# A change to a kernel

A Trainium2 kernel in raw Bass. Each change is traced through the code before it is run; then its result is given, and at the end why.

## The inputs

From the reference program:

~~~python
kernel_name = 'mk_adaln_d2_jaxref_r8_8f4403'
~~~

The reference program's inputs, by name, type and shape:

~~~text
L0_attn_x: float32 [2, 1024, 128]
L0_attn_w_qkv: float32 [384, 128]
L0_attn_w_proj: float32 [128, 128]
L0_attn_b_proj: float32 [128]
L0_attn_lambda_q1: float32 [4]
L0_attn_lambda_k1: float32 [4]
L0_attn_lambda_q2: float32 [4]
L0_attn_lambda_k2: float32 [4]
L0_attn_sub_norm_w: float32 [8]
L0_ffn_Wqkv: float32 [6, 128, 3072]
L0_ffn_q_scale: float32 [6, 64]
L0_ffn_k_scale: float32 [6, 64]
L0_ffn_Wo: float32 [6, 1024, 128]
L0_ffn_ln_g: float32 [6, 128]
L0_ffn_ln_b: float32 [6, 128]
L0_ffn_W1: float32 [6, 128, 682]
L0_ffn_b1: float32 [6, 682]
L0_ffn_W2: float32 [6, 341, 128]
L0_ffn_b2: float32 [6, 128]
L0_c: float32 [2, 128]
L0_wmod: float32 [128, 768]
L1_attn_Wq: float32 [128, 1024]
L1_attn_Wk: float32 [128, 1024]
L1_attn_Wv: float32 [128, 1024]
L1_attn_Wo: float32 [1024, 128]
L1_attn_bo: float32 [128]
L1_ffn_router_indices: int32 [256, 2]
L1_ffn_routing_weights: float32 [256, 8]
L1_ffn_gate_up_proj: float32 [8, 128, 256]
L1_ffn_gate_up_proj_bias: float32 [8, 256]
L1_ffn_down_proj: float32 [8, 128, 128]
L1_ffn_down_proj_bias: float32 [8, 128]
L1_c: float32 [2, 128]
L1_wmod: float32 [128, 768]
~~~

## The kernel

This version passes the check below. Parts that the changes do not touch are left out, as marked.

~~~python
from contextlib import ExitStack
import numpy as np
import concourse.bass as bass
from concourse import mybir
ALU = mybir.AluOpType
ACT = mybir.ActivationFunctionType
AX = mybir.AxisListType
F32 = mybir.dt.float32
BF16 = mybir.dt.bfloat16
I32 = mybir.dt.int32
ds = bass.ds
P = 128
D = 128
BATCHES, N = 2, 1024
TILES_PER_BATCH = N // P
TILES = BATCHES * TILES_PER_BATCH
STATE = BATCHES * (N + 1) + 1
DEPTH = 6
HEADS_B, DH, W = 16, 64, 32
INNER = HEADS_B * DH
MLP = int(D * 4 * 2 / 3)
CHUNKS = ((0, 128), (128, 128), (256, MLP - 256))
QK_SCALE = 8.0
NORM_FLOOR = 1e-12
GROUP = 512
GROUPS = BATCHES * N // GROUP
HEADS_A, HD_A = 16, 4
VD_A = 2 * HD_A
MAPS = BATCHES * HEADS_A * 2
SCALE_A = HD_A ** -0.5
LAMBDA_INIT = 0.8 - 0.6
EPS_A = 1e-5
SHRINK = 2.0 ** -10
CLIP_A = 2.0 ** 66
OVERFLOW_A = 2.0 ** 128 * SHRINK ** 2 / VD_A
TERMS = 6
TERMS_Q = ("hi", "hi", "mid", "mid", "hi", "lo")
TERMS_K = ("hi", "mid", "hi", "mid", "lo", "hi")
RING = 4
PAIRS_A = MAPS // 2
HEADS_C = 16
FLOOR_C = 0.001
EXPERTS = 8
INTER = 128
ROUTED = 256
TOP_K = 2
LIMIT = 7.0
ALPHA = 1.702
# ... lines 49 to 63 left out
def band_constants():
    a = (np.arange(P) % W)[:, None]
    k = np.arange(W)[None, :]
    before = np.where(k >= a, 0.0, -1e30)
    own = np.where(k <= a, 0.0, -1e30)
    band = np.repeat(np.concatenate([before, own], 1)[:, None, :], TILES, 1)
    for b in range(BATCHES):
        band[0:W, b * TILES_PER_BATCH, 0:W] = -1e30
    return np.ascontiguousarray(band.astype(np.float32))
def group_column(n):
    return (n // 2) * (N + 1) + 1 + (n % 2) * GROUP
def layer_norm(nc, tag, res, src, dst, scale, shift, groups, width, eps, update=None, staggered=False):
    mean_mat, ident = res["mean_mat"], res["ident"]
    chunks = width // P
    with nc.cleanup_on_exit(), ExitStack() as ctx:
        def sb(name, shape, dt=F32):
            return ctx.enter_context(nc.sbuf_tensor(tag + name, shape, dt))
        def sem(name):
            return nc.alloc_semaphore(tag + name)
# ... lines 83 to 87 left out
        ps_mean = [ctx.enter_context(nc.psum_tensor(tag + f"ps_mean{i}", [P, 512], F32)) for i in range(2)]
        ps_var = [ctx.enter_context(nc.psum_tensor(tag + f"ps_var{i}", [P, 512], F32)) for i in range(2)]
        ps_spread = [ctx.enter_context(nc.psum_tensor(tag + f"ps_spread{i}", [P, 512], F32)) for i in range(2)]
# ... lines 91 to 122 left out
        def _(act):
            for n in range(len(groups)):
                act.wait_ge(centred_ready, n + 1)
                if n >= 2:
                    act.wait_ge(var_ready, n - 1)
                act.activation(square[n % 2][:], centred[n % 2][:], ACT.Square).then_inc(square_ready, 1)
                act.wait_ge(var_ready, n + 1)
                act.activation(sd[n % 2][:], ps_var[n % 2][:, 0:chunks], ACT.Sqrt, bias=eps).then_inc(sd_ready, 1)
# ... lines 131 to 139 left out
            def centre(n):
                at = groups[n][0]
                dve.wait_ge(mean_ready, n + 1)
                if n >= 2:
                    dve.wait_ge(square_ready, n - 1)
                dve.tensor_tensor(centred[n % 2][:], src[:, at:at + width], ps_mean[n % 2][:, 0:width], ALU.subtract).then_inc(centred_ready, 1)
# ... lines 146 to 164 left out
STATE_GROUPS = [(group_column(n), n // 2) for n in range(GROUPS)]
def load_and_modulate(nc, res, x_in, consts_in, c_in, wmod_in):
    x, ident, mod = res["x"], res["ident"], res["mod"]
    with nc.cleanup_on_exit(), ExitStack() as ctx:
        def sb(name, shape, dt=F32):
            return ctx.enter_context(nc.sbuf_tensor("p_" + name, shape, dt))
        def sem(name):
            return nc.alloc_semaphore("p_" + name)
        tokens = sb("tokens", [P, TILES, D])
        band = sb("band", [P, TILES, 2 * W])
        c_cols = sb("c_cols", [P, 2, BATCHES])
        silu = sb("silu", [P, 2, BATCHES])
# ... lines 177 to 181 left out
        ps_x = [ctx.enter_context(nc.psum_tensor(f"p_ps_x{i}", [P, 512], F32)) for i in range(2)]
        ps_mod = ctx.enter_context(nc.psum_tensor("p_ps_mod", [P, 2, 6, BATCHES], F32))
# ... lines 184 to 195 left out
        def _(sp):
            sp.dma_start(ident[:], consts_in["ident"]).then_inc(ident_in, 16)
            sp.dma_start(tokens[:], x_in.rearrange("b (t p) d -> p (b t) d", p=P)).then_inc(x_loaded, 16)
            sp.dma_start(res["rope_base"][:], consts_in["rope"]).then_inc(consts_loaded, 16)
            sp.dma_start(band[:], consts_in["band"]).then_inc(consts_loaded, 16)
            sp.dma_start(res["causal"][:], consts_in["causal"]).then_inc(consts_loaded, 16)
            sp.dma_start(res["head_mean"][:], consts_in["head_mean"]).then_inc(consts_loaded, 16)
            sp.wait_ge(x_loaded, 16)
            sp.wait_ge(consts_loaded, 64)
        @block.gpsimd
        def _(pool):
            for t in (x, res["y"], res["z"]):
                pool.memset(t[:], 0.0).then_inc(set_up, 1)
            pool.memset(res["mean_mat"][:], 1.0 / D).then_inc(set_up, 1)
            pool.memset(res["eps"][:], 1e-5).then_inc(set_up, 1)
            pool.memset(res["inner_tile"][:], 1.0).then_inc(set_up, 1)
            pool.wait_ge(set_up, 6)
            for b in range(BATCHES):
                pool.memset(res["inner_tile"][:, b * TILES_PER_BATCH:b * TILES_PER_BATCH + 1], 0.0).then_inc(set_up, 1)
        @block.scalar
        def _(act):
            for i in range(2):
                for b in range(BATCHES):
                    act.dma_start(c_cols[:, i, b:b + 1], c_in[i][b].rearrange("(p o) -> p o", o=1)).then_inc(mod_loaded, 16)
                act.dma_start(wmod[i][:], wmod_in[i]).then_inc(mod_loaded, 16)
            act.wait_ge(mod_loaded, 96)
            act.activation(silu[:], c_cols[:], ACT.Silu).then_inc(silu_ready, 1)
# ... lines 223 to 238 left out
        def _(dve):
# ... lines 240 to 244 left out
            dve.wait_ge(consts_loaded, 64)
            dve.tensor_copy(res["band"][:], band[:]).then_inc(steps, 1)
            dve.tensor_copy(res["ident_b"][:], ident[:]).then_inc(steps, 1)
            dve.wait_ge(mod_ready, 1)
            dve.tensor_copy(raw[:], ps_mod[:]).then_inc(steps, 1)
# ... lines 250 to 261 left out
def project_maps(nc, res, h, ins):
    ident = res["ident"]
    terms_q, terms_k, v_aug = res["terms_q"], res["terms_k"], res["v_aug"]
    with nc.cleanup_on_exit(), ExitStack() as ctx:
        def sb(name, shape, dt=F32):
            return ctx.enter_context(nc.sbuf_tensor("q_" + name, shape, dt))
        def sem(name):
            return nc.alloc_semaphore("q_" + name)
# ... lines 270 to 278 left out
        ps_w = ctx.enter_context(nc.psum_tensor("q_ps_w", [P, 4, D], F32))
        ps_qk = [ctx.enter_context(nc.psum_tensor(f"q_ps_qk{i}", [P, GROUP], F32)) for i in range(2)]
        ps_v = [ctx.enter_context(nc.psum_tensor(f"q_ps_v{i}", [P, 4, D], F32)) for i in range(2)]
# ... lines 282 to 316 left out
        def _(pool):
            pool.memset(v_aug[:], 1.0).then_inc(ones_set, 1)
        @block.tensor
        def _(pe):
# ... lines 321 to 325 left out
            for i in range(2):
                for n in range(GROUPS):
                    G = i * GROUPS + n
# ... lines 329 to 378 left out
def join_maps(nc, res):
    x, joined, head_mean, ident = res["x"], res["joined"], res["head_mean"], res["ident"]
    with nc.cleanup_on_exit(), ExitStack() as ctx:
        def sb(name, shape, dt=F32):
            return ctx.enter_context(nc.sbuf_tensor("j_" + name, shape, dt))
        def sem(name):
            return nc.alloc_semaphore("j_" + name)
        CH = GROUP // P
# ... lines 387 to 398 left out
        ps_den = ctx.enter_context(nc.psum_tensor("j_ps_den", [P, 2, CH, HEADS_A], F32))
        ps_inv = ctx.enter_context(nc.psum_tensor("j_ps_inv", [P, 2, GROUP], F32))
        ps_ms = ctx.enter_context(nc.psum_tensor("j_ps_ms", [P, CH, HEADS_A], F32))
        ps_kept = ctx.enter_context(nc.psum_tensor("j_ps_kept", [P, GROUP], F32))
        ps_y = ctx.enter_context(nc.psum_tensor("j_ps_y", [P, GROUP], F32))
# ... lines 404 to 423 left out
        def _(pool):
            pool.memset(eps[:], EPS_A * SHRINK * SHRINK).then_inc(eps_set, 1)
        @block.vector
        def _(dve):
            def invert(n):
                dve.wait_ge(den_turned, n + 1)
                if n >= 2:
                    dve.wait_ge(inv_widened, n - 1)
                dve.reciprocal(inv[n % 2][:], ps_den[:]).then_inc(inv_ready, 1)
# ... lines 433 to 445 left out
            def keep(n):
                dve.wait_ge(rms_ready, n + 1)
                dve.reciprocal(inv_rms[n % 2][:], rms[n % 2][:]).then_inc(inv_rms_ready, 1)
                dve.wait_ge(inv_rms_ready, n + 1)
                if n >= 2:
                    dve.wait_ge(kept_spread, n - 1)
                dve.scalar_tensor_tensor(out=kept[n % 2][:], in0=ps_ms[:].unsqueeze(3).to_broadcast([P, CH, HEADS_A, VD_A]), scalar=OVERFLOW_A,
                                         in1=inv_rms[n % 2][:].unsqueeze(3).to_broadcast([P, CH, HEADS_A, VD_A]),
                                         op0=ALU.is_lt, op1=ALU.mult).then_inc(kept_ready, 1)
            def update(n):
                at = group_column(n)
                dve.wait_ge(gated_ready, n + 1)
                dve.tensor_tensor(x[:, at:at + GROUP], x[:, at:at + GROUP], gated[n % 2][:], ALU.add).then_inc(x_ready, 1)
            invert(0)
            for n in range(GROUPS):
                join(n)
                if n + 1 < GROUPS:
                    invert(n + 1)
                keep(n)
                dve.wait_ge(kept_spread, n + 1)
                if n >= 2:
                    dve.wait_ge(y_ready, n - 1)
                dve.tensor_tensor(normed[n % 2][:], diff[n % 2][:], ps_kept[:], ALU.mult).then_inc(normed_ready, 1)
                if n >= 1:
                    update(n - 1)
            update(GROUPS - 1)
        @block.scalar
        def _(act):
            def widen(n):
                act.wait_ge(inv_ready, n + 1)
                if n >= 2:
                    act.wait_ge(inv_spread, n - 1)
                act.activation(inv_wide[n % 2][:].rearrange("p s c h e -> p (s c h) e"),
                               inv[n % 2][:].rearrange("p s c h -> p (s c h)").unsqueeze(2).to_broadcast([P, 2 * CH * HEADS_A, VD_A]), ACT.Copy).then_inc(inv_widened, 1)
            act.wait_ge(eps_set, 1)
            widen(0)
            for n in range(GROUPS):
                b = n // 2
                act.wait_ge(clipped_ready, n + 1)
                if n >= 2:
                    act.wait_ge(ms_ready, n - 1)
                act.activation(square[n % 2][:], clipped[n % 2][:], ACT.Square, scale=SHRINK).then_inc(square_ready, 1)
                if n + 1 < GROUPS:
                    widen(n + 1)
                act.wait_ge(ms_ready, n + 1)
                if n >= 2:
                    act.wait_ge(inv_rms_ready, n - 1)
                act.activation(rms[n % 2][:], ps_ms[:], ACT.Sqrt, bias=eps[:, 0:1]).then_inc(rms_ready, 1)
                act.wait_ge(y_ready, n + 1)
                if n >= 2:
                    act.wait_ge(x_ready, n - 1)
                act.activation(gated[n % 2][:], ps_y[:], ACT.Identity, scale=res["mod"][:, 0, 2, b:b + 1], bias=res["gated_bias"][:, b:b + 1]).then_inc(gated_ready, 1)
        @block.tensor
        def _(pe):
            head_column = head_mean[:, ::VD_A]
            def denominators_of(n):
                b, lo = n // 2, (n % 2) * GROUP
                if n >= 1:
                    pe.wait_ge(inv_ready, n)
                for side in range(2):
                    for c in range(CH):
                        last_mm = pe.matmul(ps_den[:, side, c, :], joined[b][:, 1, side, lo + P * c:lo + P * c + P], head_column, start=True, stop=True)
                last_mm.then_inc(den_turned, 1)
                pe.wait_ge(inv_widened, n + 1)
                if n >= 1:
                    pe.wait_ge(mean_ready, n)
                for side in range(2):
                    for c in range(CH):
                        last_mm = pe.matmul(ps_inv[:, side, P * c:P * c + P], inv_wide[n % 2][:, side, c].rearrange("p h e -> p (h e)"),
                                            ident[:], start=True, stop=True)
                last_mm.then_inc(inv_spread, 1)
            denominators_of(0)
            for n in range(GROUPS):
                if n + 1 < GROUPS:
                    denominators_of(n + 1)
                pe.wait_ge(square_ready, n + 1)
                if n >= 1:
                    pe.wait_ge(kept_ready, n)
                for c in range(CH):
                    last_mm = pe.matmul(ps_ms[:, c, :], square[n % 2][:, P * c:P * c + P], head_column, start=True, stop=True)
                last_mm.then_inc(ms_ready, 1)
                pe.wait_ge(kept_ready, n + 1)
                if n >= 1:
                    pe.wait_ge(normed_ready, n)
                for c in range(CH):
                    last_mm = pe.matmul(ps_kept[:, P * c:P * c + P], kept[n % 2][:, c].rearrange("p h e -> p (h e)"),
                                        ident[:], start=True, stop=True)
                last_mm.then_inc(kept_spread, 1)
                pe.wait_ge(normed_ready, n + 1)
                if n >= 1:
                    pe.wait_ge(gated_ready, n)
                pe.matmul(ps_y[:], res["w_proj"][:], normed[n % 2][:], start=True, stop=True).then_inc(y_ready, 1)
def attention_maps(nc, res):
    terms_q, terms_k, v_aug, joined, ident = res["terms_q"], res["terms_k"], res["v_aug"], res["joined"], res["ident"]
    ident_b = res["ident_b"]
    with nc.cleanup_on_exit(), ExitStack() as ctx:
        def sb(name, shape, dt=F32):
            return ctx.enter_context(nc.sbuf_tensor("a_" + name, shape, dt))
        def pb(name, shape, dt=F32):
            return ctx.enter_context(nc.psum_tensor("a_" + name, shape, dt))
        def sem(name):
            return nc.alloc_semaphore("a_" + name)
        T8 = TILES_PER_BATCH
        ROWS = HD_A * TERMS
        UNITS = 2 * T8
        LEAD = 9
        HALVES = 4 * T8
        PARTS = 2 * T8
        SLOTS = 18
        EXPS = exp_of(HALVES * PAIRS_A - 1) + 1
        WARM = 24
        WARM_SLOTS = (8,)
        q_op = [sb(f"q_op{i}", [P, N], BF16) for i in range(RING)]
        k_op = [sb(f"k_op{i}", [P, N], BF16) for i in range(RING)]
        expT = sb("expT", [P, SLOTS * 512])
        minus_max = [sb(f"minus_max{i}", [P, 2, 2, T8]) for i in range(2)]
        max_hi = [sb(f"max_hi{i}", [P, 2, T8], BF16) for i in range(2)]
        max_rows = [sb(f"max_rows{i}", [4 * T8, P], BF16) for i in range(2)]
        outT = [sb(f"outT{i}", [P, 512]) for i in range(2)]
        ps_max = [pb(f"ps_max{i}", [P, N]) for i in range(2)]
        ps_scoresT = pb("ps_scoresT", [P, 3 * 512])
        ps_out = pb("ps_out", [P, 512])
        ps_row = ps_scoresT[0:4 * T8, 1024:1024 + P]
        ones_set = sem("ones_set")
        operands_in = [sem(f"operands_in{i}") for i in range(RING)]
        max_scores = sem("max_scores")
        max_taken = sem("max_taken")
        max_hi_ready = sem("max_hi_ready")
        max_lo_ready = sem("max_lo_ready")
        row_turned = sem("row_turned")
        row_held = sem("row_held")
        row_in = [sem(f"row_in{i}") for i in range(RING)]
        scoresT_ready = sem("scoresT_ready")
        exp_ready = sem("exp_ready")
        part_weighed = sem("part_weighed")
        out_held = sem("out_held")
        out_sent = [sem(f"out_sent{i}") for i in range(2)]
        def group(side, copy):
            return 32 * (2 * side + copy)
        def slot_of_unit(u):
            i = u - UNITS - LEAD
            return 4 * (i // 3) + 1 + i % 3
        turn_at = {}
        for p in range(1, PAIRS_A):
            turn_at[(slot_of_unit(UNITS * p + UNITS - 1) + 4) // 2 * 2 + 1] = p
        part_at, w = {}, 0
        for e in range(5, EXPS):
            if w < 3 * (e // 4) + e % 4 - 3 and not (e - 1 in part_at and w % PARTS == 0):
                part_at[e] = w
                w += 1
        left_over = range(w, PARTS * PAIRS_A)
        block = ctx.enter_context(nc.Block())
        @block.sync
        def _(sp):
            def operands(p):
                slot = p % RING
                for side in range(2):
                    for copy in range(2):
                        lo = group(side, copy)
                        sp.dma_start(q_op[slot][lo:lo + ROWS, :], terms_q[2 * p + side]).then_inc(operands_in[slot], 16)
                        sp.dma_start(k_op[slot][lo:lo + ROWS, :], terms_k[2 * p + side]).then_inc(operands_in[slot], 16)
            def rows(p):
                slot = p % RING
                sp.wait_ge(row_held, p + 1)
                for side in range(2):
                    for copy in range(2):
                        lo = group(side, copy) + ROWS
                        sp.dma_start(q_op[slot][lo:lo + 2, :], max_rows[p % 2][2 * T8 * side:2 * T8 * side + 2 * T8, :]).then_inc(row_in[slot], 16)
            def store(p):
                b, head = divmod(p, HEADS_A)
                at = VD_A * head
                sp.wait_ge(out_held, p + 1)
                for side in range(2):
                    for half in range(2):
                        for kind in range(2):
                            lo = group(side, half) + VD_A * kind
                            sp.dma_start(joined[b][at:at + VD_A, kind, side, 512 * half:512 * half + 512],
                                         outT[p % 2][lo:lo + VD_A, :]).then_inc(out_sent[p % 2], 16)
            for p in range(RING - 1):
                sp.wait_ge(ones_set, p + 1)
                operands(p)
            rows(0)
            for p in range(PAIRS_A):
                if p == 0:
                    sp.wait_ge(ones_set, RING)
                else:
                    sp.wait_ge(part_weighed, PARTS * p)
                if p + RING - 1 < PAIRS_A:
                    operands(p + RING - 1)
                if p + 1 < PAIRS_A:
                    rows(p + 1)
                if p >= 1:
                    store(p - 1)
            store(PAIRS_A - 1)
            for done in out_sent:
                sp.wait_ge(done, 128 * PAIRS_A // 2)
        @block.gpsimd
        def _(pool):
            for t in k_op:
                pool.memset(t[:], 1.0).then_inc(ones_set, 1)
            for p in range(PAIRS_A):
                pool.wait_ge(max_taken, UNITS * (p + 1))
                if p >= 2:
                    pool.wait_ge(max_lo_ready, p - 1)
                pool.tensor_copy(max_hi[p % 2][:], minus_max[p % 2][:, :, 0, :]).then_inc(max_hi_ready, 1)
                pool.wait_ge(max_hi_ready, p + 1)
                pool.tensor_tensor(minus_max[p % 2][:, :, 1, :], minus_max[p % 2][:, :, 0, :], max_hi[p % 2][:], ALU.subtract).then_inc(max_lo_ready, 1)
        @block.scalar
        def _(act):
            def row_copy(p):
                act.wait_ge(row_turned, p + 1)
                if p >= 2:
                    act.wait_ge(row_in[(p - 2) % RING], 64 * ((p - 2) // RING + 1))
                act.activation(max_rows[p % 2][:], ps_row, ACT.Copy).then_inc(row_held, 1)
            def out_copy(p):
                act.wait_ge(part_weighed, PARTS * (p + 1))
                if p >= 2:
                    act.wait_ge(out_sent[p % 2], 128 * (p // 2))
                act.activation(outT[p % 2][:], ps_out[:], ACT.Copy).then_inc(out_held, 1)
            row_copy(0)
            for e in range(EXPS):
                first = 3 * (e // 2) + 2 * (e % 2)
                size = min(2 - e % 2, HALVES * PAIRS_A - first)
                end = first + size
                if e in turn_at:
                    row_copy(turn_at[e])
                act.wait_ge(scoresT_ready, end)
                if end > SLOTS:
                    act.wait_ge(part_weighed, 2 * ((end - 1 - SLOTS) // 4 + 1))
                to, at = 512 * (first % SLOTS), 512 * (first % 3)
                act.activation(expT[:, to:to + 512 * size], ps_scoresT[:, at:at + 512 * size], ACT.Exp, scale=SCALE_A).then_inc(exp_ready, 1)
                if e in part_at and part_at[e] % PARTS == PARTS - 1:
                    out_copy(part_at[e] // PARTS)
            out_copy(PAIRS_A - 1)
        @block.tensor
        def _(pe):
            def max_scores_of(u):
                p, qt, side = u // UNITS, u % UNITS // 2, u % 2
                slot = p % RING
                if u % UNITS == 0:
                    pe.wait_ge(operands_in[slot], 128 * (p // RING + 1))
                if u >= 2:
                    pe.wait_ge(max_taken, u - 1)
                for half in range(2):
                    lo = group(side, half)
                    last_mm = pe.matmul(ps_max[u % 2][:, 512 * half:512 * half + 512], q_op[slot][lo:lo + ROWS, P * qt:P * qt + P],
                                        k_op[slot][lo:lo + ROWS, 512 * half:512 * half + 512], start=True, stop=True)
                last_mm.then_inc(max_scores, 1)
            def turn_row(p):
                pe.wait_ge(max_lo_ready, p + 1)
                pe.transpose(ps_row, minus_max[p % 2][:].rearrange("p s k t -> p (s k t)"), ident[:]).then_inc(row_turned, 1)
            def scores(e):
                first = 3 * (e // 2) + 2 * (e % 2)
                for n in range(first, min(first + 2 - e % 2, HALVES * PAIRS_A)):
                    p, kt, side, half = n // HALVES, n % HALVES // 4, 1 - n % 4 // 2, n % 2
                    slot = p % RING
                    lo = group(side, half)
                    if n % HALVES == 0:
                        pe.wait_ge(row_in[slot], 64 * (p // RING + 1))
                    pe.matmul(ps_scoresT[:, 512 * (n % 3):512 * (n % 3) + 512], k_op[slot][lo:lo + ROWS + 2, P * kt:P * kt + P],
                              q_op[slot][lo:lo + ROWS + 2, 512 * half:512 * half + 512], start=True, stop=True).then_inc(scoresT_ready, 1)
            def weigh(w):
                p, kt, part = w // PARTS, w % PARTS // 2, w % 2
                b, head = divmod(p, HEADS_A)
                n = HALVES * p + 4 * kt
                if part == 0:
                    pe.wait_ge(exp_ready, exp_of(n + 3) + 1)
                if w % PARTS == 0 and p >= 1:
                    pe.wait_ge(out_held, p)
                for place, (side, half) in enumerate(((1, 0), (1, 1), (0, 0), (0, 1))):
                    lo = group(side, half)
                    at = 512 * ((n + place) % SLOTS) + 256 * part
                    last_mm = pe.matmul(ps_out[lo:lo + 32, 256 * part:256 * part + 256], v_aug[:, b * T8 + kt, head, :], expT[:, at:at + 256],
                                        start=(kt == 0 and part == 0), stop=(kt == T8 - 1), skip_group_check=True)
                last_mm.then_inc(part_weighed, 1)
            def warm():
                for _ in range(WARM):
                    pe.matmul(ps_scoresT[:, 0:512], ident_b[:], k_op[0][:, 0:512], start=True, stop=True)
            for u in range(UNITS + 2):
                max_scores_of(u)
            turn_row(0)
            for u in range(UNITS + 2, UNITS + LEAD):
                max_scores_of(u)
            pe.wait_ge(row_held, 1)
            u = UNITS + LEAD
            for e in range(EXPS):
                if e % 4 and u < UNITS * PAIRS_A:
                    max_scores_of(u)
                    u += 1
                if e >= 2:
                    pe.wait_ge(exp_ready, e - 1)
                if e in WARM_SLOTS:
                    warm()
                if e in turn_at:
                    turn_row(turn_at[e])
                    pe.wait_ge(row_held, turn_at[e] + 1)
                scores(e)
                if e in part_at:
                    weigh(part_at[e])
            for w in left_over:
                weigh(w)
        @block.vector
        def _(dve):
            for u in range(UNITS * PAIRS_A):
                p, qt, side = u // UNITS, u % UNITS // 2, u % 2
                dve.wait_ge(max_scores, u + 1)
                if u % UNITS == 0 and p >= 2:
                    dve.wait_ge(row_turned, p - 1)
                dve.tensor_reduce(minus_max[p % 2][:, side, 0, qt:qt + 1], ps_max[u % 2][:], AX.X, ALU.max, negate=True).then_inc(max_taken, 1)
def exp_of(n):
    return 2 * (n // 3) + (n % 3 == 2)
def local_blocks(nc, res, wts):
    y, z, ident, ident_b, mean_mat = res["y"], res["z"], res["ident"], res["ident_b"], res["mean_mat"]
    rope_base, band, inner_tile = res["rope_base"], res["band"], res["inner_tile"]
    PAIRS = HEADS_B // 2
    with nc.cleanup_on_exit(), ExitStack() as ctx:
        def sb(name, shape, dt=F32):
            return ctx.enter_context(nc.sbuf_tensor("b_" + name, shape, dt))
        def pb(name, shape, dt=F32):
            return ctx.enter_context(nc.psum_tensor("b_" + name, shape, dt))
        def sem(name):
            return nc.alloc_semaphore("b_" + name)
        w_qkv = sb("w_qkv", [P, 2 * 3 * INNER])
        w_o = sb("w_o", [P, PAIRS, D])
        w_1 = sb("w_1", [P, 2 * MLP])
        w_2 = sb("w_2", [P, 3, D])
        bias_1 = sb("bias_1", [P, 6])
        vecs = sb("vecs", [P, 3])
        head_scale = sb("head_scale", [P, 4, DH])
        rope = sb("rope", [P, 2 * 4 * TILES_PER_BATCH, DH])
        xs = [sb(f"xs{i}", [P, P]) for i in range(2)]
        square_q = sb("square_q", [P, INNER])
        square_k = sb("square_k", [P, INNER])
        rot_q = sb("rot_q", [P, HEADS_B, DH])
        rot_k = sb("rot_k", [P, HEADS_B, DH])
        turned_q = sb("turned_q", [P, HEADS_B, DH])
        turned_k = sb("turned_k", [P, HEADS_B, DH])
        norm2 = sb("norm2", [P, 2 * HEADS_B])
        unused = sb("unused", [P, 1])
        norm = sb("norm", [P, 2 * HEADS_B])
        floored = sb("floored", [P, 2 * HEADS_B])
        inv_norm = sb("inv_norm", [P, 2 * HEADS_B])
        qT = sb("qT", [P, PAIRS, P])
        kT = [sb(f"kT{i}", [P, PAIRS, 2, W + P]) for i in range(2)]
        v = [sb(f"v{i}", [P, INNER]) for i in range(2)]
        v_edge = [sb(f"v_edge{i}", [P, INNER]) for i in range(2)]
        probs = sb("probs", [P, HEADS_B, 2, W])
        row_max = sb("row_max", [P, HEADS_B])
        row_sum = sb("row_sum", [P, HEADS_B])
        inv_sum = sb("inv_sum", [P, HEADS_B])
        packed = sb("packed", [P, HEADS_B, W])
        probsT = sb("probsT", [P, HEADS_B, P])
        edgeT = sb("edgeT", [P, HEADS_B, W])
        ones = sb("ones", [P, HEADS_B])
        outT = sb("outT", [P, PAIRS, P])
        centred = sb("centred", [P, GROUP])
        square_z = sb("square_z", [P, GROUP])
        sd = sb("sd", [P, GROUP // P])
        inv_sd = sb("inv_sd", [P, GROUP // P])
        scaled = sb("scaled", [P, GROUP])
        xn = sb("xn", [P, 2, GROUP])
        gelu = sb("gelu", [P, 3, GROUP])
        gated = sb("gated", [P, 3, GROUP])
        psQ = pb("psQ", [P, INNER])
        psK = pb("psK", [P, INNER])
        psS = pb("psS", [P, INNER])
        psD = [pb(f"psD{i}", [P, 512]) for i in range(2)]
        ps_gate = [psQ[:, 0:512], psQ[:, 512:1024], psK[:, 0:512]]
        ps_up = [psK[:, 512:1024], psS[:, 0:512], psS[:, 512:1024]]
        ps_norm = [psS[:, 512:1024], psD[1][:]]
        ps_y = [psD[0][:], psK[:, 0:512]]
        zeroed = sem("zeroed")
        w_qkv_in = sem("w_qkv_in")
        w_o_in = sem("w_o_in")
        scales_in = sem("scales_in")
        w_mlp_in = sem("w_mlp_in")
        rope_ready = sem("rope_ready")
        xs_ready = sem("xs_ready")
        q_ready = sem("q_ready")
# ... lines 825 to 876 left out
        LAST = DEPTH - 1
        TABLES = 4 * T8
        def tile_at(b, s, lag):
            return (b * T8 + s - lag) % TILES if isinstance(s, int) else b * T8 + s - lag
        def column(t):
            return t * P + t // T8 + 1
        def first_half(l, b):
            return isinstance(l, int) and l == 0 and b == 0
# ... lines 885 to 912 left out
        def _(sp):
            def load_qkv(l, slot):
                at = slot * 3 * INNER
                sp.dma_start(w_qkv[:, ds(at, 3 * INNER)], wts["Wqkv"][ds(l, 1)].rearrange("o p n -> p (o n)")).then_inc(w_qkv_in, 16)
            def load_o(l):
                sp.dma_start(w_o[:], wts["Wo"][ds(l, 1)].rearrange("o (c p) n -> p (o c) n", p=P)).then_inc(w_o_in, 16)
            def load_scales(l):
                for i, name in ((0, "q_scale"), (2, "k_scale")):
                    row = wts[name][ds(l, 1)]
                    sp.dma_start(head_scale[:, i, :], row.to_broadcast([P, DH])).then_inc(scales_in, 16)
                    sp.dma_start(head_scale[:, i + 1, 0:DH // 2], row[:, DH // 2:DH].to_broadcast([P, DH // 2])).then_inc(scales_in, 16)
                    sp.dma_start(head_scale[:, i + 1, DH // 2:DH], row[:, 0:DH // 2].to_broadcast([P, DH // 2])).then_inc(scales_in, 16)
            def load_mlp(l):
                sp.dma_start(w_1[:], wts["W1"][ds(l, 1)].rearrange("o p n -> p (o n)")).then_inc(w_mlp_in, 16)
                w2 = wts["W2"][ds(l, 1)].rearrange("o m n -> (o m) n")
                for c, (lo, size) in enumerate(CHUNKS):
                    sp.dma_start(w_2[0:size, c, :], w2[lo:lo + size, :]).then_inc(w_mlp_in, 16)
                for half in range(2):
                    b1 = wts["b1"][ds(l, 1)].rearrange("o n -> (o n)")
                    for c, (lo, size) in enumerate(CHUNKS):
                        sp.dma_start(bias_1[0:size, 3 * half + c:3 * half + c + 1],
                                     b1[half * MLP + lo:half * MLP + lo + size].rearrange("(p o) -> p o", o=1)).then_inc(w_mlp_in, 16)
                for i, name in enumerate(("ln_g", "ln_b", "b2")):
                    sp.dma_start(vecs[:, i:i + 1], wts[name][ds(l, 1)].rearrange("o p -> p o")).then_inc(w_mlp_in, 16)
            def step(l, b, s, par, lags, ahead=None):
                if 0 in lags:
                    T = l * TILES + b * T8 + s
                    sp.wait_ge(v_held, 2 * T + 2)
                    sp.dma_start(v_edge[par][P - W:P, :], v[1 - par][P - W:P, :]).then_inc(v_edge_in, 16)
# ... lines 942 to 961 left out
        def _(pool):
# ... lines 963 to 974 left out
            def tokens_of(t, par):
                pool.tensor_copy(xs[par][:], y[:, ds(column(t), P)]).then_inc(xs_ready, 1)
            def tables(l):
                pool.wait_ge(scales_in, 16 * 6 * (l + 1))
                for i in range(4):
                    pool.tensor_tensor(rope[:, ds(l % 2 * TABLES + i * T8, T8), :], rope_base[:, i],
                                       head_scale[:, i:i + 1, :].to_broadcast([P, T8, DH]), ALU.mult).then_inc(rope_ready, 1)
            def middle(l, b):
                if b == 1 and not (isinstance(l, int) and l == LAST):
                    tables(l + 1)
            def step(l, b, s, par, lags, ahead=None):
                T = l * TILES + b * T8 + s
                def add(rot, turned, parts, added):
                    pool.wait_ge(parts, 2 * T + 2)
                    pool.tensor_tensor(turned[:], rot[:], turned[:], ALU.add).then_inc(added, 1)
                def unit(rot, turned, added, ready, used, lo):
                    pool.wait_ge(added, T + 1)
                    pool.wait_ge(inv_norm_ready, T + 1)
                    pool.wait_ge(used, 2 * T)
                    pool.tensor_tensor(rot[:], turned[:], inv_norm[:, lo:lo + HEADS_B].unsqueeze(2).to_broadcast([P, HEADS_B, DH]),
                                       ALU.mult).then_inc(ready, 1)
# ... lines 996 to 1031 left out
        def _(act):
            act.wait_ge(zeroed, 10)
            def norm_start(l, b, n):
                G = l * GROUPS + 2 * b + n
                act.wait_ge(centred_ready, G + 1)
                act.wait_ge(var_ready, G)
                act.activation(square_z[:], centred[:], ACT.Square).then_inc(square_z_ready, 1)
            def norm_end(l, b, n):
                G = l * GROUPS + 2 * b + n
                act.wait_ge(var_ready, G + 1)
                act.activation(sd[:], ps_norm[n][:, 0:4], ACT.Sqrt, bias=res["eps"][:, 0:1]).then_inc(sd_ready, 1)
                act.wait_ge(scaled_ready, G + 1)
                act.activation(xn[:, n, :], scaled[:], ACT.Identity, bias=vecs[:, 1:2]).then_inc(xn_ready, 1)
            def step(l, b, s, par, lags, ahead=None):
                T = l * TILES + b * T8 + s
# ... lines 1047 to 1077 left out
                def out_copy(half):
                    act.wait_ge(wo_ready, T - 2)
                    act.wait_ge(out_half, 2 * (T - 2) + half + 1)
                    act.activation(outT[:, 4 * half:4 * half + 4, :].rearrange("p a b -> p (a b)"), psD[half][:], ACT.Copy).then_inc(outT_held, 1)
# ... lines 1082 to 1102 left out
            def mlp(l, b, begun, ended):
                for n in range(2):
                    G = l * GROUPS + 2 * b + n
                    act.wait_ge(gated_ready, 3 * G)
                    for c, (lo, size) in enumerate(CHUNKS):
                        act.wait_ge(gate_ready, 3 * G + c + 1)
                        act.activation(gelu[0:size, c, :], ps_gate[c][0:size, :], ACT.Gelu, bias=bias_1[0:size, 3 + c:4 + c]).then_inc(gelu_ready, 1)
                    if n == 0:
                        norm_start(l, b, 1)
                        norm_end(l, b, 1)
            stream(act, step, None, mlp)
        @block.tensor
        def _(pe):
            pe.wait_ge(zeroed, 10)
            def mean(l, b, n, ended):
                at = group_column(2 * b + n)
                pe.wait_ge(z_ready, ended)
                pe.matmul(ps_norm[n], mean_mat[:], z[:, at:at + GROUP], start=True, stop=True).then_inc(mean_ready, 1)
            def variance(l, b, n):
                G = l * GROUPS + 2 * b + n
                pe.wait_ge(centred_ready, G + 1)
                pe.wait_ge(square_z_ready, G + 1)
                for c in range(GROUP // P):
                    last_mm = pe.matmul(ps_norm[n][:, c:c + 1], square_z[:, P * c:P * c + P], mean_mat[:, 0:1], start=True, stop=True)
                last_mm.then_inc(var_ready, 1)
            def spread(l, b, n):
                pe.wait_ge(inv_sd_ready, l * GROUPS + 2 * b + n + 1)
                for c in range(GROUP // P):
                    last_mm = pe.matmul(ps_norm[n][:, P * c:P * c + P], inv_sd[:, c:c + 1].to_broadcast([P, P]), ident[:], start=True, stop=True)
                last_mm.then_inc(spread_ready, 1)
            def step(l, b, s, par, lags, ahead=None):
                T = l * TILES + b * T8 + s
# ... lines 1135 to 1137 left out
                def turn(src, unit, held, done):
                    pe.wait_ge(unit, T)
                    for half in range(2):
                        if held is not None:
                            pe.wait_ge(held, 2 * (T - 1) + half + 1)
                        for pair in range(4 * half, 4 * half + 4):
                            last_mm = pe.transpose(psD[half][:, P * (pair % 4):P * (pair % 4) + P],
                                                   src[:, 2 * pair:2 * pair + 2, :].rearrange("p a b -> p (a b)"), ident[:])
                        last_mm.then_inc(done, 1)
                def project(ps, ready, used, squared, lo):
                    pe.wait_ge(used, 2 * T)
                    pe.wait_ge(squared, T)
                    for half in range(2):
                        last_mm = pe.matmul(ps[:, 512 * half:512 * half + 512], xs[par][:],
                                            w_qkv[:, ds(w_at + lo + 512 * half, 512)], start=True, stop=True)
                    last_mm.then_inc(ready, 1)
# ... lines 1154 to 1166 left out
                if 1 in lags:
                    if 2 in lags:
                        pe.wait_ge(z_ready, T - 2)
                    for half in range(2):
                        pe.matmul(psS[:, 512 * half:512 * half + 512].rearrange("p (a b) -> p a b", b=2 * W), ident_b[:],
                                  band[:, ds(tile_at(b, s, 1), 1), :].to_broadcast([P, 8, 2 * W]), start=True, stop=False, skip_group_check=True)
                    pe.wait_ge(qT_held, 2 * T)
                    pe.wait_ge(kT_old, T)
# ... lines 1175 to 1237 left out
            def mlp(l, b, begun, ended):
# ... lines 1239 to 1246 left out
                for n in range(2):
                    G = l * GROUPS + 2 * b + n
# ... lines 1249 to 1271 left out
        def _(dve):
            dve.wait_ge(zeroed, 10)
            def centre(l, b, n):
                G = l * GROUPS + 2 * b + n
                at = group_column(2 * b + n)
                dve.wait_ge(mean_ready, G + 1)
                dve.wait_ge(scaled_ready, G)
                dve.wait_ge(square_z_ready, G)
                dve.tensor_tensor(centred[:], z[:, at:at + GROUP], ps_norm[n], ALU.subtract).then_inc(centred_ready, 1)
            def invert(l, b, n):
                G = l * GROUPS + 2 * b + n
                dve.wait_ge(sd_ready, G + 1)
                dve.wait_ge(spread_ready, G)
                dve.reciprocal(inv_sd[:], sd[:]).then_inc(inv_sd_ready, 1)
            def scale(l, b, n):
                G = l * GROUPS + 2 * b + n
                dve.wait_ge(spread_ready, G + 1)
                dve.wait_ge(xn_ready, G)
                dve.scalar_tensor_tensor(out=scaled[:], in0=centred[:], scalar=vecs[:, 0:1], in1=ps_norm[n], op0=ALU.mult, op1=ALU.mult).then_inc(scaled_ready, 1)
            def step(l, b, s, par, lags, ahead=None):
                T = l * TILES + b * T8 + s
                def rotary_cos(ps, rot, parts, halfT, tab):
                    dve.wait_ge(halfT, 2 * T)
                    dve.tensor_tensor(rot[:], ps[:].rearrange("p (h d) -> p h d", d=DH),
                                      rope[:, ds(l % 2 * TABLES + tab * T8 + s, 1), :].to_broadcast([P, HEADS_B, DH]), ALU.mult).then_inc(parts, 1)
                def rotary_sin(ps, turned, parts, tab):
                    swapped = ps[:].rearrange("p (h s d) -> p h s d", s=2, d=DH // 2)[:, :, ::-1, :]
                    table = rope[:, ds(l % 2 * TABLES + (tab + 1) * T8 + s, 1), :].to_broadcast([P, HEADS_B, DH]).rearrange("p h (s d) -> p h s d", s=2)
                    dve.tensor_tensor(turned[:].rearrange("p h (s d) -> p h s d", s=2), swapped, table, ALU.mult).then_inc(parts, 1)
                def squared_norm(squares, squared, lo):
                    dve.wait_ge(squared, T + 1)
                    dve.tensor_reduce(norm2[:, lo:lo + HEADS_B], squares[:].rearrange("p (h d) -> p h d", d=DH), AX.X, ALU.add).then_inc(norm2_ready, 1)
# ... lines 1304 to 1341 left out
                def add_projection():
                    dve.wait_ge(wo_ready, T - 1)
                    at = column(tile_at(b, s, 2))
                    dve.tensor_tensor(z[0:64, ds(at, P)], y[0:64, ds(at, P)], psS[0:64, 0:P], ALU.add)
                    dve.tensor_tensor(z[64:P, ds(at + 1, P)], y[64:P, ds(at + 1, P)], psS[64:P, 0:P], ALU.add).then_inc(z_ready, 1)
# ... lines 1347 to 1365 left out
            def mlp(l, b, begun, ended):
                for n in range(2):
                    G = l * GROUPS + 2 * b + n
# ... lines 1369 to 1387 left out
def linear_attention(nc, res, h, wts, before):
    x, ident, causal, mod = res["x"], res["ident"], res["causal"], res["mod"]
    PAIRS = HEADS_C // 2
    AUG = DH + 1
    with nc.cleanup_on_exit(), ExitStack() as ctx:
        def sb(name, shape, dt=F32):
            return ctx.enter_context(nc.sbuf_tensor("c_" + name, shape, dt))
        def pb(name, shape, dt=F32):
            return ctx.enter_context(nc.psum_tensor("c_" + name, shape, dt))
        def sem(name):
            return nc.alloc_semaphore("c_" + name)
# ... lines 1399 to 1419 left out
            def _(sp):
                for i, (to, name) in enumerate(((w_q, "L1_attn_Wq"), (w_k, "L1_attn_Wk"), (w_v, "L1_attn_Wv"))):
                    sp.dma_start(to[:], wts[name]).then_inc(loaded[i], 16)
                sp.dma_start(w_o[:], wts["L1_attn_Wo"].rearrange("(c p) n -> p c n", p=P)).then_inc(loaded[3], 16)
                sp.dma_start(bias_o[:], wts["L1_attn_bo"].rearrange("(p o) -> p o", o=1)).then_inc(bias_in, 16)
# ... lines 1425 to 1451 left out
        def column(turn, par):
            return par * (N + 1) + 1 + turn * P
        def peeled(step):
            def run(eng):
                step(eng, 0, 0, (0,), False)
                step(eng, 0, 1, (0, 1), False)
                with eng.Fori(1, TILES // 2) as turn:
                    step(eng, turn, 0, (0, 1, 2), True)
                    step(eng, turn, 1, (0, 1, 2), True)
                step(eng, TILES // 2, 0, (1, 2), True)
                step(eng, TILES // 2, 1, (2,), True)
            return run
        block = ctx.enter_context(nc.Block())
        @block.gpsimd
        def _(pool):
            for t in kT + state:
                pool.memset(t[:], 0.0).then_inc(cleared, 1)
            for t in v:
                pool.memset(t[:], 1.0).then_inc(ones_set, 1)
            def step(eng, turn, par, lags, steady):
                g = 2 * turn + par
                if 2 in lags:
                    eng.wait_ge(gated_ready, g - 1)
                    at = column(turn - 1, par)
                    eng.tensor_tensor(x[:, ds(at, P)], x[:, ds(at, P)], gated[:], ALU.add).then_inc(x_ready, 1)
            peeled(step)(pool)
# ... lines 1478 to 1577 left out
        def _(dve):
# ... lines 1579 to 1581 left out
            def normalise(eng, T, j, par):
                eng.wait_ge(out_ready, 4 * T + j + 1)
                sums = ps_out[j % 2][:, 0:4 * AUG].rearrange("p (h e) -> p h e", e=AUG)
                eng.reciprocal(inv[j % 2][:], sums[:, :, DH]).then_inc(inv_ready, 1)
                eng.wait_ge(inv_ready, 4 * T + j + 1)
                eng.tensor_tensor(attn[par][:, 4 * j:4 * j + 4, :], sums[:, :, 0:DH],
                                  inv[j % 2][:].unsqueeze(2).to_broadcast([P, 4, DH]), ALU.mult).then_inc(attn_ready, 1)
            def step(eng, turn, par, lags, steady):
                g = 2 * turn + par
                prev = 1 - par
                T = g - 1
# ... lines 1593 to 1634 left out
def experts(nc, res, h, wts, before):
    x, ident = res["x"], res["ident"]
    PARTS = ROUTED // P
    tokens = slice(1, 1 + ROUTED)
    with nc.cleanup_on_exit(), ExitStack() as ctx:
        def sb(name, shape, dt=F32):
            return ctx.enter_context(nc.sbuf_tensor("d_" + name, shape, dt))
        def pb(name, shape, dt=F32):
            return ctx.enter_context(nc.psum_tensor("d_" + name, shape, dt))
        def sem(name):
            return nc.alloc_semaphore("d_" + name)
# ... lines 1646 to 1667 left out
            def _(sp):
                sp.dma_start(chosen_i[:], wts["L1_ffn_router_indices"].rearrange("(c p) k -> p c k", p=P)).then_inc(loaded, 16)
                sp.dma_start(router[:], wts["L1_ffn_routing_weights"].rearrange("(c p) e -> p c e", p=P)).then_inc(loaded, 16)
                sp.dma_start(bias_rows[:], wts["L1_ffn_gate_up_proj_bias"]).then_inc(loaded, 16)
                sp.dma_start(bias_out[:], wts["L1_ffn_down_proj_bias"]).then_inc(loaded, 16)
                sp.dma_start(w_in[:], wts["L1_ffn_gate_up_proj"].rearrange("e p n -> p e n")).then_inc(w_loaded[0], 16)
                sp.dma_start(w_out[:], wts["L1_ffn_down_proj"].rearrange("e p n -> p e n")).then_inc(w_loaded[1], 16)
# ... lines 1675 to 1699 left out
        def _(pool):
            for e in range(EXPERTS):
                pool.memset(numbers[:, e:e + 1], float(e)).then_inc(numbers_set, 1)
            for e in range(EXPERTS):
                s = e % 2
                pool.wait_ge(up1_ready, e + 1)
                pool.wait_ge(weighted_ready, e + 1)
                if e >= 2:
                    pool.wait_ge(out_ready, e - 1)
                pool.tensor_tensor(inter[s][:], up1[s][:], weighted[s][:], ALU.mult).then_inc(inter_ready, 1)
# ... lines 1710 to 1744 left out
        def _(act):
            for e in range(EXPERTS):
                act.wait_ge(gate_held, e + 1)
                if e >= 2:
                    act.wait_ge(weighted_ready, e - 1)
                act.activation(silu[e % 2][:], gate[e % 2][:], ACT.Silu, scale=ALPHA).then_inc(silu_ready, 1)
# ... lines 1751 to 1789 left out
def store(nc, res, out):
    x, ident = res["x"], res["ident"]
    with nc.cleanup_on_exit(), ExitStack() as ctx:
        rows = [ctx.enter_context(nc.sbuf_tensor(f"o_rows{n}", [P, 4, D], F32)) for n in range(GROUPS)]
        ps_rows = [ctx.enter_context(nc.psum_tensor(f"o_ps_rows{n}", [P, 4, D], F32)) for n in range(GROUPS)]
        turned = nc.alloc_semaphore("o_turned")
        held = nc.alloc_semaphore("o_held")
        sent = nc.alloc_semaphore("o_sent")
        block = ctx.enter_context(nc.Block())
        @block.tensor
        def _(pe):
            for n in range(GROUPS):
                for c in range(4):
                    at = group_column(n) + P * c
                    last_mm = pe.transpose(ps_rows[n][:, c, :], x[:, at:at + P], ident[:])
                last_mm.then_inc(turned, 1)
        @block.vector
        def _(dve):
            for n in range(GROUPS):
                dve.wait_ge(turned, n + 1)
                dve.tensor_copy(rows[n][:], ps_rows[n][:]).then_inc(held, 1)
        @block.sync
        def _(sp):
            for n in range(GROUPS):
                b, lo = n // 2, (n % 2) * GROUP
                sp.wait_ge(held, n + 1)
                sp.dma_start(out[b, lo:lo + GROUP, :].rearrange("(c p) d -> p c d", p=P), rows[n][:]).then_inc(sent, 16)
            sp.wait_ge(sent, 16 * GROUPS)
def build(nc, ins, consts, out):
    terms_q = nc.dram_tensor("terms_q", [MAPS, HD_A * TERMS, N], BF16).ap()
    terms_k = nc.dram_tensor("terms_k", [MAPS, HD_A * TERMS, N], BF16).ap()
    with ExitStack() as ctx:
        def sb(name, shape, dt=F32):
            return ctx.enter_context(nc.sbuf_tensor(name, shape, dt))
        res = {
            "x": sb("x", [P, STATE]), "y": sb("y", [P, STATE]), "z": sb("z", [P, STATE]),
            "mod": sb("mod", [P, 2, 6, BATCHES]),
            "ident": sb("ident", [P, P]), "ident_b": sb("ident_b", [P, P], BF16),
            "mean_mat": sb("mean_mat", [P, P]), "head_mean": sb("head_mean", [P, P]),
            "causal": sb("causal", [P, P]), "eps": sb("eps", [P, 1]),
            "rope_base": sb("rope_base", [P, 4, TILES_PER_BATCH, DH]), "band": sb("band", [P, TILES, 2 * W], BF16),
            "inner_tile": sb("inner_tile", [P, TILES]),
        }
# ... lines 1833 to 1835 left out
        with ExitStack() as inner:
            def sb_a(name, shape, dt=F32):
                return inner.enter_context(nc.sbuf_tensor(name, shape, dt))
# ... lines 1839 to 1846 left out
        def norm_1a():
            layer_norm(nc, "n1a_", res, res["x"], res["z"], mod[:, 1, 1, :], mod[:, 1, 0, :], STATE_GROUPS, GROUP, res["eps"][:, 0:1],
                       update=(y, mod[:, 0, 5, :]))
        def norm_1b():
            layer_norm(nc, "n1b_", res, res["x"], y, mod[:, 1, 4, :], mod[:, 1, 3, :], [(1, 0)], ROUTED, res["eps"][:, 0:1])
# ... lines 1852 to 1854 left out
INPUTS = (
# ... lines 1856 to 1863 left out
def shape_constants():
    same = np.kron(np.eye(HEADS_A), np.ones((VD_A, VD_A)))
    return {
        "ident": np.eye(P, dtype=np.float32),
        "rope": rotary_constants(),
        "band": band_constants(),
        "causal": np.triu(np.ones((P, P), np.float32)),
        "head_mean": (same / VD_A).astype(np.float32),
    }
def kernel(**inputs):
# ... lines 1874 to 1877 left out
    for name in INPUTS:
        arrays[name] = np.ascontiguousarray(inputs[name])
        ins[name] = nc.dram_tensor(name, list(arrays[name].shape), mybir.dt.from_np(arrays[name].dtype), kind="ExternalInput").ap()
    for name, value in shape_constants().items():
        arrays["const_" + name] = value
        consts[name] = nc.dram_tensor("const_" + name, list(value.shape), F32, kind="ExternalInput").ap()
    out = nc.dram_tensor("out", [BATCHES, N, D], F32, kind="ExternalOutput").ap()
# ... lines 1885 to 1888 left out
~~~

## The check

Each version is built for the chip and then run in the instruction-level simulator with its race detector on. The run must end, and the outputs must be finite and agree with the reference within bounds. A version can fail by a data race, a semaphore race, a deadlock, NaN or inf, wrong values, a read of memory that it has not written, or a refusal by the build. The simulator fills memory that was never written with NaN and refuses most reads of bytes that still belong to an earlier tile.

## Change 1, to the kernel above

~~~diff
--- before.py
+++ after.py
@@ -553,8 +553,8 @@
         PARTS = 2 * T8
         SLOTS = 18
         EXPS = exp_of(HALVES * PAIRS_A - 1) + 1
-        WARM = 24
-        WARM_SLOTS = (8,)
+        WARM = 8
+        WARM_SLOTS = range(8, EXPS, 22)
         q_op = [sb(f"q_op{i}", [P, N], BF16) for i in range(RING)]
         k_op = [sb(f"k_op{i}", [P, N], BF16) for i in range(RING)]
         expT = sb("expT", [P, SLOTS * 512])
@@ -720,7 +720,7 @@
                 last_mm.then_inc(part_weighed, 1)
             def warm():
                 for _ in range(WARM):
-                    pe.matmul(ps_scoresT[:, 0:512], ident_b[:], k_op[0][:, 0:512], start=True, stop=True)
+                    pe.matmul(ps_scoresT[:, 0:512], ident_b[:], res["band"][:].rearrange("p t k -> p (t k)")[:, 0:512], start=True, stop=True)
             for u in range(UNITS + 2):
                 max_scores_of(u)
             turn_row(0)
~~~

### Trace

1. The diff, in its order.
   - Hunk 1: `WARM` goes from 24 to 8. `WARM_SLOTS` goes from `(8,)` to `range(8, EXPS, 22)`. This sets how often `warm()` runs on the tensor queue; it writes `ps_scoresT[:, 0:512]`, one PSUM bank.
   - Hunk 2: the moving operand of `warm()` goes from `k_op[0][:, 0:512]` to `res["band"]` flattened, columns 0:512. No semaphore, tag or allocation changes.

2. The trips. `MAPS` = 2·16·2 = 64, `PAIRS_A` = 32, `HALVES` = 4·8 = 32. `exp_of(1023)` = 2·341 + 0 = 682, so `EXPS` = 683. The range gives 8, 30, 52, ..., 668 (8 + 22·30); 690 is outside. That is 31 slots and 248 matmuls. Start and stride are even, so every slot is even.

3. Does the warm write hit a bank the scalar engine still reads? `first = 3 * (e // 2) + 2 * (e % 2)`.
   - e = 8: first = 12, so scores 12 and 13 go to banks 0 and 1. Exp 6 (first 9) read banks 0 and 1; exp 7 (first 11) reads bank 2.
   - Before `warm()` stands `pe.wait_ge(exp_ready, e - 1)`, here 7: exps 0 to 6 are complete. Only exp 7 may be running, in bank 2.
   - e = 30: first 45, banks 0 and 1. The wait is for 29, so exp 28 (first 42, banks 0 and 1) is done; exp 29 (first 44) is in bank 2.
   - e = 668: first 1002, 1002 mod 3 = 0. The wait is for 667; exp 666 is done and exp 667 (first 1001) reads bank 2.
   The warm write touches only bank 0, so neither overlap nor a bank collision arises. An odd slot would have met exp e-1 in bank 0, but the range contains none.

4. Can a warm product survive into an exp? After `warm()` at e comes `scores(e)`, whose first matmul has n = first, n % 3 = 0. It writes all 128 partitions and 512 columns of bank 0 with `start=True`. At e = 668 n = 1002 is below 1024, so it exists. Exp e waits for `scoresT_ready` at `end`, incremented by these matmuls. The Trainium skill's TensorE page states that matmuls start and complete in program order, so the warm writes precede the score write. Every warm value is overwritten.

5. Does a warm start flag disturb an open group? `weigh` keeps a group open over a pair in `ps_out`. The Trainium skill's PSUM page limits the clear to the 2 KiB bank of the output. `ps_max` takes 2·2 banks, `ps_scoresT` 3 and `ps_out` 1, 8 in all; `ps_out` has its own bank. Score matmuls are all single `start=True, stop=True`. Nothing open lies in bank 0.

6. Does the warm write meet the row transpose? `ps_row` is `ps_scoresT[0:32, 1024:1152]`, bank 2. Keys of `turn_at` have the form `(...) // 2 * 2 + 1`, which is odd, so they never coincide with an even warm slot. A `row_copy` read in bank 2 is outside columns 0:512.

7. Operand shape. `res["band"]` is `[P, TILES, 2 * W]` BF16 = [128, 16, 64], in one contiguous row of 1024 elements. `p t k -> p (t k)` gives [128, 1024], and 0:512 is inside. `ident_b` is [128, 128] BF16. The output is [128, 512] fp32, 2 KiB, one bank. Both operands are BF16 in SBUF starting at partition 0, so the product is legal.

8. Who writes the band before the first read? The sync queue loads `band[:]` in full ([128, 16, 64] from `band_constants`). `dve.wait_ge(consts_loaded, 64)` covers exactly four DMAs of 16: rope, band, causal, head_mean. Then `dve.tensor_copy(res["band"][:], band[:])` fills all of it, directly before the copy that fills `ident_b` on the same queue, each incrementing `steps`. Both occur in an earlier stage's block. The stage order in `build` is left out; the printed work of `attention_maps` already depends on `ident` loaded in that same stage. No printed stage writes `res["band"]` again, and it belongs to the outer context, so no later tile takes its bytes.

9. Could the values yield NaN or inf? The entries are 0 or -1e30, finite in bf16. The identity product gives 1·(-1e30) plus zeros, which is finite in fp32.

10. Was the old operand a hazard for repeated slots? `k_op[0]` is refilled by DMA for pairs 4, 8 and so on, but `warm()` no longer reads it. The new operand has no concurrent writer in this block.

11. Could the extra work block anything? `warm()` has no wait and no increment. It only delays the tensor queue, and all semaphore counts stay as they were.

12. Weighing. The riskiest new access is the bank 0 write at slots 30 to 668; it is closed by `pe.wait_ge(exp_ready, e - 1)` with even e, and by the full overwrite in `scores(e)`. No fault was found, so the forecast is that this version passes.

Verdict before the run: it passes the check (chance of passing: 96 in 100).

### Result

The version passed the check. It also gave the right result on a Trainium2 chip.

## Why change 1 passed

A near version failed with a data race:

~~~text
RaceCondition: Single-core race (core 0)
READ(a_k_op0) without proper synchronization with prior op WRITE(a_k_op0) that updates a_operands_in0 to 160, but this READ only waited on a_operands_in0 >= 128 since its last clear or decrement (356 increments before that are not counted). The prior op is SDMA packets on HWDGE queue of SP (qSPDynamicHW) engines 0,1,2,3,4,5,6,7,8,9,10,11 (#94 on engine 0).
Prior Instruction I-595 :  SP DMACopy out=[dt.bfloat16@a_k_op0_set:[[1024, 24], [1, 1024]]] in=[dt.bfloat16@terms_k_set+196608:[[1024, 24], [1, 1024]]] queue=qSPDynamicHW mode=Copy oob_is_err=True cce_op=AluOpType.bypass single_packet=False ant_dge_precooked=True  update:S[a_operands_in0]+=16
[cut]
~~~

From that version to this one:

~~~diff
--- before.py
+++ after.py
@@ -721,5 +721,5 @@
             def warm():
                 for _ in range(WARM):
-                    pe.matmul(ps_scoresT[:, 0:512], ident_b[:], k_op[0][:, 0:512], start=True, stop=True)
+                    pe.matmul(ps_scoresT[:, 0:512], ident_b[:], res["band"][:].rearrange("p t k -> p (t k)")[:, 0:512], start=True, stop=True)
             for u in range(UNITS + 2):
                 max_scores_of(u)
~~~

The place most easily broken was the SBUF operand of `warm()`. With slots running on to e = 668, it must be stable throughout the pass. `res["band"]` is: the printed lines fill it once, by `dve.tensor_copy(res["band"][:], band[:])` in the loading stage, and nothing printed in `attention_maps` writes it.

The near version still read `k_op[0][:, 0:512]`. Its message names that read against the SP DMA from `terms_k_set+196608`; 196608 / (24·1024) = 8, so the source is `terms_k[8]`, pair 4, side 0. Pair 0 brings `operands_in0` to 128 (8 DMAs of 16); pair 4's first q and k DMAs make 144 and 160. A warm-up after that refill began had waited for 128 only. The rule, from the message: a read of bytes that an SP DMA has rewritten needs a wait covering that write.

In the starting kernel the only slot was 8. It preceded the 16th part, and SP issues `operands(4)` only after `part_weighed` reaches 16, so the refill followed the read.

The output side holds by `pe.wait_ge(exp_ready, e - 1)`: at even e only exp e-1 may run, in bank 2, and `scores(e)` overwrites bank 0.

The trace in hindsight. The forecast was right. Steps 8 and 10 decided it: the band has no writer in this block, and `k_op[0]` is refilled for pairs 4 and 8, which is exactly what the near version's race shows. Steps 3 and 4 close the PSUM side; recounting gives 31 slots, 248 matmuls, firsts 12, 45 and 1002, and exp 667 at 1001 in bank 2, as written. Step 8 rests partly on the left-out order in `build` and the left-out end of the loading stage; the simulator pass settles that doubt for the race detector, and the chip run gave a right result.

To carry over. When dummy matmuls with one early slot are spread over a whole loop, check that their input buffer is not refilled by DMA later in the loop, and that each new slot's wait frees the output bank.
